# A change to a kernel

A Trainium2 kernel in raw Bass. Each change is traced through the code before it is run; then its result is given, and at the end why.

## The inputs

From the reference program:

~~~python
kernel_name = 'mk_gnn_resnorm_d1_gnn_r32_7b1ed2'
~~~

The reference program's inputs, by name, type and shape:

~~~text
x: float32 [50000, 160]
src: int32 [50000]
dst: int32 [50000]
edge_attr_16: float32 [50000, 16]
edge_attr_4: float32 [50000, 4]
node_vec1: float32 [50000, 1]
L0_gnn_Wfc1: float32 [16, 64]
L0_gnn_Wfc2: float32 [64, 192]
L0_gnn_Wsc0: float32 [64, 64]
L0_gnn_Wsc1: float32 [32, 32]
L0_gnn_Wl1_0: float32 [64, 64]
L0_gnn_Wl1_1: float32 [32, 32]
L0_gnn_Wl2_s: float32 [96, 64]
L0_gnn_Wl2_v: float32 [96, 32]
L0_gnn_Wa: float32 [96, 1]
~~~

## The kernel

This version passes the check below. Parts that the changes do not touch are left out, as marked.

~~~python
from contextlib import ExitStack
import concourse.bass as bass
from concourse import mybir
P = 128
F32 = mybir.dt.float32
I32 = mybir.dt.int32
ALU = mybir.AluOpType
ACT = mybir.ActivationFunctionType
AX_X = mybir.AxisListType.X
MUL0, MUL1 = 64, 32
VEC = 3 * MUL1
D = MUL0 + VEC
FC_IN, FC_H = 16, 64
HID = MUL0 + MUL1
BLOCK = 8
PAIRS = BLOCK // 2
QUAD = 4
GAT_RING = 4
SHA_RING = 6
AHEAD = 2
CONSTANTS = 20
STARTS = 44
GROUP = 4
RING = 4
X_RING = 6
PART = 6
LAST_GROUPS = 4
EPS = 1e-5
XW = 1 + D
G_TURNED = MUL1
G_SPREAD = MUL1 + XW
G_Q = 0, G_SPREAD + MUL0 + 1
G_X1 = G_Q[0] + MUL1, G_Q[1] + MUL1
G_A = G_X1[0] + VEC, G_SPREAD + MUL0
G_X0 = G_A[0] + 1
GW = 2 * (G_X1[1] - G_X1[0])
GATE, CNT, LABEL = 0, 1 + D, 2 + D
SW = 2 + D
AW = 3 + D
RCNT, GRA = SW, SW + 1
HALF = 64
WP = 60
WC_ROWS = 3
WINDOW = WC_ROWS * WP
Y_A = MUL1
Y_C = Y_A + 1 + D
YW = Y_C + 1 + MUL0
W_H = 0
W_W = W_H + 2 * P
W_E0 = W_W + 2 * P
W_E1 = W_E0 + P
W_YA = W_E1 + P
W_Y1 = W_YA + MUL1 + 1 + MUL0
W_SA = W_Y1 + VEC + 1 + MUL0
W_SB = W_SA + P
WC = W_SB + P
LAST = D - P
def gnn_kernel(nc, turned, spread, x_g, src_t, dst_t, dst_rows, sh_t, ea_t, weights, out):
    NP = turned.shape[0]
    T = src_t.shape[1]
    NB = T // BLOCK
    NQ = T // 2
    NS = T // QUAD
    NG = NP // (P * GROUP)
    NT = NP // P
    EP = T * P
    BASE = EP + WINDOW
    ROWS = NP + P
    EARLY = -(-RING * GROUP * WINDOW // (BLOCK * P))
    FILL = max(f for f in range(1, 9) if ROWS // P % f == 0)
    CH = 4
    assert NB > STARTS // 2 + X_RING + 2 and NG // RING > 2 and NG % 2 == 0 and T <= 512 and NT < CH * P
    inv8, inv32 = MUL0 ** -0.5, MUL1 ** -0.5
    inv96 = HID ** -0.5
    inv_fc = FC_H ** -0.5
    rows = nc.dram_tensor("rows", [BASE + ROWS, AW], F32, kind="Internal").ap()
    starts_dram = nc.dram_tensor("starts_dram", [CH * P], F32, kind="Internal").ap()
    with ExitStack() as ctx:
        def sb(name, shape, dt=F32):
            return ctx.enter_context(nc.sbuf_tensor(name, shape, dt))
        def sem(name):
            return ctx.enter_context(nc.semaphore(name))
        ps = ctx.enter_context(nc.psum_tensor("ps", [P, 8, 512], F32))
        wt = sb("wt", [P, WC])
        wy = sb("wy", [P, WC - W_YA])
        ident = sb("ident", [P, P])
        later_mask = sb("later_mask", [P, P])
# ... lines 88 to 102 left out
        wrong = sb("wrong", [P, 1])
# ... lines 104 to 128 left out
        qprod = sb("qprod", [P, QUAD, 3, MUL1])
        t_sb = sb("t_sb", [P, 2, 3, 2, P])
        h_sb = sb("h_sb", [P, 2, 2, P])
        e_sb = sb("e_sb", [P, 2, 4 * P])
        mid = sb("mid", [P, 2, 2, 2, 2, P])
        z = sb("z", [P, 2, 2, 1 + D])
        msg = sb("msg", [P, BLOCK, AW])
# ... lines 136 to 152 left out
        shift = sb("shift", [P, RING, GROUP])
        def scratch(tile, first, dims, dt=F32):
            flat = tile[:].rearrange("p g k w -> p (g k w)")[:, first:first + dims[0] * dims[1]]
            return flat.bitcast(dt).rearrange("p (a b) -> p a b", b=dims[1])
        below = scratch(fin, 0, (CH, T))
# ... lines 158 to 162 left out
        h_ps = ps[:, 0:2, 3 * P:4 * P]
        e_ps = ps[:, 2:4, :]
        w_ps = ps[:, 4:6, :]
        y_ps = [ps[:, n:n + 2, 0:YW] for n in (2, 6)]
        heads_ps = ps[:, 6:8, YW:YW + T // 2]
        wrong_ps = ps[0:1, 6, YW + T // 2:YW + T // 2 + 1]
        g_ps = ps[:, 7, 0:SW]
        xt_ps = ps[:, 0:2, :].rearrange("p c (k e) -> p (c k) e", e=P)
# ... lines 171 to 193 left out
        wy_ready = sem("wy_ready")
# ... lines 195 to 228 left out
        y_ready = [sem(f"y_ready{t}") for t in range(2)]
# ... lines 230 to 272 left out
        def edge_steps(step, between={}):
            for d in range(NS + 3):
                step(d)
                if d in between:
                    between[d]()
        def alive(d, behind):
            return 0 <= d - behind < NS
        def node_steps(engine, step):
            for g in range(NG + 8):
                step(g // RING, g % RING)
        def group_alive(i, b, behind):
            return not isinstance(i, int) or 0 <= RING * i + b - behind < NG
        def group_has(i, b, behind):
            return not isinstance(i, int) or RING * i + b - behind >= 0
        def groups(i, b, behind=0):
            return RING * i + (b - behind + 1)
        def side(h):
            return slice(h * HALF, h * HALF + WP)
        def block_rows(ap, first):
            return ap[bass.ds(first * P, P), :]
        @block.sync
        def _(sp):
# ... lines 295 to 298 left out
            sp.dma_start(srcs[:, 0:2 * BLOCK], src_t[:, 0:2 * BLOCK]).then_inc(srcs_in, 16)
            sp.dma_start(sh_all[:, first[0]], sh_t[:, first[0]]).then_inc(tables_in, 16)
            sp.dma_start(wt[:, 0:W_YA], weights[:, 0:W_YA]).then_inc(weights_in, 16)
            sp.dma_start(ea_all[:, first[1]], ea_t[:, first[1]]).then_inc(weights_in, 16)
            sp.dma_start(srcs[:, 2 * BLOCK:T], src_t[:, 2 * BLOCK:T]).then_inc(more_srcs_in, 16)
            sp.dma_start(wt[:, W_YA:WC], weights[:, W_YA:WC]).then_inc(more_weights_in, 16)
            sp.dma_start(dsts_i[:], dst_t).then_inc(dsts_in, 16)
            with nc.allow_non_contiguous_dma("one number of each tile of edges, once"):
# ... lines 307 to 312 left out
            def load_features(n):
                part = slice((2 + PART * n) * P, min(2 + PART * (n + 1), NB) * P)
                sp.dma_start(ea_all[:, part], ea_t[:, part]).then_inc(features_in[n], 16)
            sp.wait_ge(gathered[QUAD - 1], 16)
            sp.dma_start(sh_all[:, rest], sh_t[:, rest]).then_inc(sh_rest_in, 16)
            load_features(0)
            def store_messages(i):
                for half in range(2):
                    sp.wait_ge(msg_ready[1], PAIRS * i + (2 * half + 2))
                    sp.dma_start(
                        rows[bass.ds(i * (BLOCK * P) + half * (4 * P), 4 * P), :].rearrange(
                            "(p n) w -> p (n w)", n=4),
                        msg[:, 4 * half:4 * half + 4, :].rearrange("p n w -> p (n w)")
                    ).then_inc(messages_out[half], 16)
            def load_nodes(g):
                n = g % X_RING
                sp.dma_start(xin[:, n].rearrange("p k w -> p (k w)"), block_rows(x_g, g)
                             ).then_inc(x_in[n], 16)
# ... lines 331 to 363 left out
            with sp.If(is_general != 0):
                store_messages(NB - 1)
                for half in range(2):
                    sp.wait_ge(messages_out[half], 16 * NB)
                sp.wait_ge(pads_out, 16)
                sp.wait_ge(zeros_set, 2)
# ... lines 370 to 378 left out
                def load_tile(t):
                    sp.dma_start(g_msg[:], rows[bass.ds(t * P, P), :]).then_inc(g_loaded, 16)
                    sp.dma_start(g_dst[:], dst_rows[bass.ds(t * P, P)].partition_broadcast(P)
                                 ).then_inc(g_loaded, 16)
# ... lines 383 to 389 left out
            with sp.Else():
                for half in range(2):
                    sp.wait_ge(messages_out[half], 16 * EARLY)
                for b in range(RING):
                    load_windows(0, b)
                store_messages(NB - 1)
                for half in range(2):
                    sp.wait_ge(messages_out[half], 16 * NB)
                sp.wait_ge(pads_out, 16)
            def step(i, b):
                if group_alive(i, b, 0):
                    if group_has(i, b, RING):
                        load_windows(i, b)
                    if group_has(i, b, RING) and group_alive(i, b, RING - X_RING):
                        sp.wait_ge(pre_ready, groups(i, b, RING))
                        sp.wait_ge(ra_ready, groups(i, b, RING))
                        load_nodes(RING * (i - 1) + b + X_RING)
                if b % 2 == 1 and group_alive(i, b, 8) and RING * i + b - 8 < NG - LAST_GROUPS:
                    sp.wait_ge(fin_ready, groups(i, b, 8))
                    sp.dma_start(block_rows(out, i * (RING // 2) + (b - 9) // 2),
                                 fin[:, b - 1:b + 1].rearrange("p g k w -> p (g k w)")
                                 ).then_inc(stored[b // 2], 16)
# ... lines 412 to 419 left out
            for g in range(2):
                sp.wait_ge(fin_ready, NG - 2 + g)
                sp.wait_ge(last_fin_ready, 1 + g)
                sp.dma_start(block_rows(out, n)[:, g * half:(g + 1) * half],
                             fin[:, 2 * (n % 2) + g].rearrange("p k w -> p (k w)")
                             ).then_inc(stored[n % 2], 16)
# ... lines 426 to 428 left out
        def _(pool):
# ... lines 430 to 438 left out
            def more_constants():
                for ap, pattern, base, mult in (
                        (column[:], [[1, P]], 0, 0),
                        (tile_base[:], [[GROUP * P, NG], [P, 2]], 0, 0),
# ... lines 443 to 446 left out
                    nc.gpsimd.iota(ap.bitcast(I32), pattern=pattern, base=base,
                                   channel_multiplier=mult).then_inc(iotas_set, 1)
                pool.wait_ge(iotas_set, 6)
                nc.gpsimd.iota(tile_base[side(1), :].bitcast(I32),
# ... lines 451 to 462 left out
            def step(d):
                if not alive(d, 0):
                    return
                if d == 2 * BLOCK // QUAD:
                    pool.wait_ge(more_srcs_in, 16)
                for k in range(2):
                    slot = d % GAT_RING * 2 + k
                    if d >= GAT_RING:
                        pool.wait_ge(t_ready, 2 * (d - GAT_RING) + k + 1)
                    pool.sem_inc(gather_go, 1)
                    for t, of, first in ((0, turned, G_TURNED), (1, spread, G_SPREAD)):
                        tile = QUAD * d + 2 * k + t
                        pool.indirect_dma_start(
                            out=gat[:, slot, first:first + of.shape[1]], out_offset=None, in_=of,
                            in_offset=bass.IndirectOffsetOnAxis(ap=srcs[:, tile:tile + 1], axis=0)
                        ).then_inc(gathered[2 * slot + t], 16)
            def find_windows():
                pool.wait_ge(at_tile_i_ready, 1)
                for c in range(CH):
                    pool.indirect_dma_start(
                        out=picked[:, c, :], out_offset=None,
                        in_=dst_rows.rearrange("(t p) -> t p", p=P),
                        in_offset=bass.IndirectOffsetOnAxis(ap=at_tile_i[:, c:c + 1], axis=0)
                    ).then_inc(picked_in, 16)
            edge_steps(step, {CONSTANTS: more_constants, STARTS - 6: find_windows})
            pool.wait_ge(prepared, 1)
            with pool.If(pool.value_load(general_i[0:1, 0:1], min_val=0, max_val=1) != 0):
                with pool.Fori(0, T) as t:
# ... lines 491 to 493 left out
                    pool.indirect_dma_start(
                        out=rows, out_offset=bass.IndirectOffsetOnAxis(ap=g_row[:, 0:1], axis=0),
                        in_=g_sum[:], in_offset=None, compute_op=ALU.add).then_inc(g_added, 16)
            def step(i, b):
                b0, b3 = b % 2, (b - 3) % 2
                if group_alive(i, b, 0):
                    n = (RING * i + b) % X_RING
                    pool.wait_ge(x_in[n], 16 * ((RING * i + b) // X_RING + 1))
                    if group_has(i, b, 2):
                        pool.wait_ge(xt_ready, groups(i, b, 2))
                    nc.gpsimd.tensor_tensor(
                        xa[:, b0, GROUP, :].rearrange("p (k w) -> p k w", k=GROUP),
                        xin[:, n, :, 1 + P:XW],
                        xin[:, n, :, 0:1].broadcast_to([P, GROUP, LAST]), ALU.mult)
                    nc.gpsimd.tensor_tensor(
                        xa[:, b0, 0:GROUP, :], xin[:, n, :, 1:1 + P],
                        xin[:, n, :, 0:1].broadcast_to([P, GROUP, P]), ALU.mult
                    ).then_inc(xa_ready, 1)
                    pool.wait_ge(win_in[b], 16 * GROUP * (i + 1))
                    if group_has(i, b, 2):
                        pool.wait_ge(hot_ready, groups(i, b, 2))
                    nc.gpsimd.tensor_tensor(
                        lab[:, b0], win[:, b, :, :, LABEL],
                        tile_base[:, bass.ds((RING * i + b) * 2, 2)].unsqueeze(2)
                        .broadcast_to([P, 2, WC_ROWS]), ALU.subtract).then_inc(lab_ready, 1)
                if group_alive(i, b, 3):
                    slot = (b - 3) % RING
                    pool.wait_ge(agg_ready, groups(i, b, 3))
                    pool.wait_ge(pre_ready, groups(i, b, 3))
                    if group_has(i, b, 3 + RING):
                        pool.wait_ge(fin_ready, groups(i, b, 3 + RING))
                    nc.gpsimd.tensor_tensor(res[:, slot], agg[:, b3], pre[:, b3], ALU.add
                                            ).then_inc(res_ready, 1)
            node_steps(pool, step)
        @block.tensor
        def _(pe):
            pe.wait_ge(weights_in, 32)
            pe.wait_ge(consts_ready, 4)
            def first_layer(q):
                if q >= 1:
                    pe.wait_ge(h_out, 2 * q)
                    pe.wait_ge(t_out, 2 * q)
                if q % 2 == 0 and q // 2 >= 2 and (q // 2 - 2) % PART == 0:
                    pe.wait_ge(features_in[(q // 2 - 2) // PART], 16)
                for k in range(2):
                    half = slice(k * 4 * FC_IN, (k + 1) * 4 * FC_IN)
                    w = W_H + q % 2 * P
                    nc.tensor.matmul(h_ps[:, k], wt[half, w:w + P], eas[half, q // 2, :],
                                     start=True, stop=True)
            def turn(q, k):
                pe.wait_ge(q_ready, q + 1)
                slot = q % GAT_RING * 2 + k
                nc.tensor.transpose(t_ps[:, k, 0, :], gat[:, slot, G_X0:G_X0 + P], ident[:])
                for t in range(2):
                    last = nc.tensor.transpose(t_ps[:, k, 1 + t, :],
                                               gat[:, slot, G_Q[t]:G_Q[t] + P], ident[:])
                last.then_inc(t_ready, 1)
            def weigh(q):
                b = q % 2
                pe.wait_ge(t_out, 2 * q + 2)
                for t in range(2):
                    if q >= 2:
                        pe.wait_ge(msg_ready[t], 2 * (q - 2) + 1)
                    if q >= 1:
                        pe.wait_ge(e_out[t], q)
                    nc.tensor.matmul(e_ps[:, t, 2 * P:4 * P], wt[:, W_E1:W_E1 + P],
                                     t_sb[:, b, 1 + t].rearrange("p k e -> p (k e)"),
                                     start=True, stop=True)
                for t in range(2):
                    half = slice(t * MUL0, (t + 1) * MUL0)
                    last = nc.tensor.matmul(e_ps[:, t, 0:2 * P], wt[half, W_E0:W_E0 + P],
                                            t_sb[half, b, 0].rearrange("p k e -> p (k e)"),
                                            start=True, stop=True)
                last.then_inc(e_ready, 1)
                pe.wait_ge(h_out, 2 * q + 2)
                if q >= 1:
                    for t in range(2):
                        pe.wait_ge(mid_ready[t], q)
                for c in range(2):
                    w = W_W + c * P
                    for t in range(2):
                        half = slice(t * FC_H, (t + 1) * FC_H)
                        last = nc.tensor.matmul(w_ps[:, t, 2 * c * P:2 * (c + 1) * P],
                                                wt[half, w:w + P],
                                                h_sb[half, b].rearrange("p k e -> p (k e)"),
                                                start=True, stop=True)
                last.then_inc(w_ready, 1)
            def combine(q, k):
                p, y = 2 * q + k, y_ps[k]
                if p == 1:
                    pe.wait_ge(heads_out, 2)
                for t in range(2):
                    if p == 0:
                        pe.wait_ge(wy_ready, 8)
                    pe.wait_ge(mid_ready[t], q + 1)
                    if k == 0:
                        pe.wait_ge(e_out[t], min(q + 2, NS))
                    if q >= 1:
                        pe.wait_ge(msg_ready[t], p - 1)
                    nc.tensor.matmul(y[:, t, 0:W_Y1 - W_YA], mid[:, q % 2, t, 0, k, :],
                                     wy[:, 0:W_Y1 - W_YA], start=True, stop=True)
                    nc.tensor.matmul(y[:, t, W_Y1 - W_YA:YW], mid[:, q % 2, t, 1, k, :],
                                     wy[:, W_Y1 - W_YA:W_SA - W_YA],
                                     start=True, stop=True).then_inc(y_ready[t], 1)
            def step(d):
                if alive(d, 0):
                    first_layer(d)
                for k in range(2):
                    if alive(d, 0):
                        turn(d, k)
                    if alive(d, 3):
                        combine(d - 3, k)
                if alive(d, 1):
                    weigh(d - 1)
            def spread_heads():
                pe.wait_ge(heads_ready, 1)
                for n in range(2):
                    last = nc.tensor.matmul(heads_ps[:, n, :], ones[0:1, :],
                                            heads[:, n * (T // 2):(n + 1) * (T // 2)],
                                            start=True, stop=True)
                last.then_inc(heads_spread, 1)
                pe.wait_ge(wrong_ready, 1)
                nc.tensor.matmul(wrong_ps, wrong[:], ones[:, 0:1], start=True,
                                 stop=True).then_inc(wrong_summed, 1)
            edge_steps(step, {1: spread_heads})
            pe.wait_ge(prepared, 1)
            with pe.If(pe.value_load(general_i[0:1, 0:1], min_val=0, max_val=1) != 0):
                with pe.Fori(0, T) as t:
                    pe.wait_ge(g_same_ready, t + 1)
                    nc.tensor.matmul(g_ps, g_same[:], g_msg[:, 0:SW], start=True,
                                     stop=True).then_inc(g_summed, 1)
            def step(i, b):
                if group_alive(i, b, 0):
                    if group_has(i, b, 1):
                        pe.wait_ge(xt_out, groups(i, b, 1))
                    pe.wait_ge(xa_ready, groups(i, b))
                    for k in range(GROUP + 1):
                        last = nc.tensor.transpose(xt_ps[:, k, :], xa[:, b % 2, k, :], ident[:])
                    last.then_inc(xt_ready, 1)
                if group_alive(i, b, 1):
                    b1 = (b - 1) % 2
                    pe.wait_ge(hot_ready, groups(i, b, 1))
                    if group_has(i, b, 3):
                        pe.wait_ge(agg_ready, groups(i, b, 3))
                    for k in range(2):
                        for c in range(WC_ROWS):
                            for h in range(2):
                                last = nc.tensor.matmul(
                                    agg_ps[b1][:, 2 * h + k, 0:SW], hot[side(h), b1, k, c, :],
                                    win[side(h), (b - 1) % RING, k, c, 0:SW],
                                    start=c == 0, stop=c == WC_ROWS - 1)
                    last.then_inc(agg_done, 1)
                    pe.wait_ge(xt_out, groups(i, b, 1))
                    if group_has(i, b, 2):
                        pe.wait_ge(pre_ready, groups(i, b, 2))
                    for k in range(GROUP):
                        nc.tensor.matmul(sca_ps[:, k, :], xt[:, b1, k, :],
                                         wy[:, W_SA - W_YA:W_SB - W_YA], start=True, stop=True)
                    last = nc.tensor.matmul(scb_ps.rearrange("p k w -> p (k w)"),
                                            xt[:, b1, GROUP, :],
                                            wy[:, W_SB - W_YA:WC - W_YA], start=True, stop=True)
                    last.then_inc(sc_ready, 1)
            for t in range(2):
                pe.wait_ge(msg_ready[t], NQ)
            node_steps(pe, step)
        @block.scalar
        def _(act):
            act.wait_ge(consts_ready, 4)
            nc.scalar.activation(std[:, 0, 0:1], eps[:], ACT.Silu).then_inc(table_ready, 1)
            def take_turned(q, k):
                p, b = 2 * q + k, q % 2
                act.wait_ge(t_ready, p + 1)
                if q >= 2:
                    act.wait_ge(w_ready, q - 1)
                    act.wait_ge(e_ready, q - 1)
                nc.scalar.activation(h_sb[:, b, k, :], h_ps[:, k], ACT.Silu,
                                     scale=FC_IN ** -0.5).then_inc(h_out, 1)
                nc.scalar.activation(t_sb[:, b, :, k, :], t_ps[:, k], ACT.Copy).then_inc(t_out, 1)
            def take_second(q, k):
                p = 2 * q + k
                for t in range(2):
                    act.wait_ge(y_ready[t], p + 1)
                    if p >= 2:
                        act.wait_ge(msg_ready[t], p - 1)
                    nc.scalar.activation(z[:, k, t, 0:1 + MUL0], y_ps[k][:, t, Y_C:YW],
                                         ACT.Copy).then_inc(zc_ready[t], 1)
            def step(d):
                for k in range(2):
                    if alive(d, 0):
                        take_turned(d, k)
                    if alive(d, 3):
                        take_second(d - 3, k)
                if alive(d, 1):
                    q = d - 1
                    act.wait_ge(e_ready, q + 1)
                    for t in range(2):
                        if q >= 1:
                            act.wait_ge(mid_ready[t], q)
                        nc.scalar.activation(e_sb[:, t, :], e_ps[:, t], ACT.Copy
                                             ).then_inc(e_out[t], 1)
            edge_steps(step)
            def take_std(g):
                past = g % RING
                act.wait_ge(stats_ready, g + 1)
                if g >= RING:
                    act.wait_ge(rstd_ready, g + 1 - RING)
                else:
                    act.wait_ge(table_ready, 1)
                nc.scalar.activation(std[:, past], stats[:, past, :, 2], ACT.Sqrt,
                                     scale=1.0 / D, bias=eps[:, 0:1]).then_inc(std_ready, 1)
            def normalise(g, tiles):
                past = g % RING
                act.wait_ge(shift_ready, g + 1)
                if g >= RING:
                    act.wait_ge(stored[past // 2], 16 * (g // RING))
                for k in range(tiles):
                    last = nc.scalar.activation(fin[:, past, k, :], res[:, past, k, :],
                                                ACT.Identity, bias=shift[:, past, k:k + 1],
                                                scale=rstd[:, past, k:k + 1])
                last.then_inc(fin_ready, 1)
            def step(i, b):
                b0, old = b % 2, RING * i + b - 5
                if 0 <= old <= NG - LAST_GROUPS:
                    take_std(old)
                if old == NG - LAST_GROUPS:
                    take_std(old + 1)
                if group_alive(i, b, 0):
                    act.wait_ge(xt_ready, groups(i, b))
                    if group_has(i, b, 2):
                        act.wait_ge(sc_ready, groups(i, b, 2))
                    nc.scalar.activation(xt[:, b0, 0:GROUP].rearrange("p k e -> p (k e)"),
                                         ps[:, 0, :], ACT.Copy)
                    nc.scalar.activation(xt[:, b0, GROUP], xt_ps[:, GROUP, :], ACT.Copy
                                         ).then_inc(xt_out, 1)
                if group_alive(i, b, 2):
                    act.wait_ge(coef_ready, groups(i, b, 2))
                    if group_has(i, b, 4):
                        act.wait_ge(res_ready, groups(i, b, 4))
                    for k in range(GROUP):
                        last = nc.scalar.activation(agg[:, b0, k, :], agg_ps[b0][:, k, 1:1 + D],
                                                    ACT.Copy, scale=coef[:, b0, k:k + 1])
                    last.then_inc(agg_ready, 1)
                if 0 <= old < NG - LAST_GROUPS:
                    normalise(old, GROUP)
                elif old == NG - LAST_GROUPS:
                    take_std(old + 2)
                    normalise(old, GROUP)
                    normalise(old + 2, GROUP)
                    take_std(old + 3)
                    normalise(old + 3, GROUP // 2)
            node_steps(act, step)
        @block.vector
        def _(dve):
            dve.wait_ge(tables_in, 16)
            dve.wait_ge(consts_ready, 4)
            def slots(q):
                return slice(q % GAT_RING * 2, q % GAT_RING * 2 + 2)
            def prepare(q):
                ring = q % SHA_RING
# ... lines 753 to 761 left out
                nc.vector.tensor_tensor(
                    sha[:, ring].rearrange("p (k t) m -> p k t m", t=2),
                    shs[:, QUAD * q:QUAD * (q + 1), :].rearrange("p (k t) m -> p k t m", t=2),
                    a.broadcast_to([P, 2, 2, 4]), ALU.mult).then_inc(sha_ready, 1)
                tiles = gat[:, slots(q), :].rearrange("p k (t w) -> p (k t) w", t=2)
                if q >= 1:
                    dve.wait_ge(q_ready, q)
                dve.wait_ge(sha_ready, q + 1)
                nc.vector.tensor_tensor(
                    qprod[:],
                    tiles[:, :, G_X1[0]:G_X1[0] + VEC].rearrange("p t (m u) -> p t m u", m=3),
                    sha[:, ring, :, 1:4].unsqueeze(3).broadcast_to([P, QUAD, 3, MUL1]),
                    ALU.mult).then_inc(qprod_ready, 1)
                dve.wait_ge(qprod_ready, q + 1)
                nc.vector.tensor_reduce(tiles[:, :, G_Q[0]:G_Q[0] + MUL1],
                                        qprod[:].rearrange("p t m u -> p t u m"), AX_X,
                                        ALU.add).then_inc(q_ready, 1)
            def multiply(q, t):
                dve.wait_ge(w_ready, q + 1)
                dve.wait_ge(e_out[t], q + 1)
                if q >= 2:
                    dve.wait_ge(y_ready[t], 2 * (q - 2) + 2)
                nc.vector.tensor_tensor(
                    mid[:, q % 2, t].rearrange("p c k e -> p (c k e)"), w_ps[:, t], e_sb[:, t],
                    ALU.mult).then_inc(mid_ready[t], 1)
            def label(q):
                half = slice(q % 2 * QUAD, (q % 2 + 1) * QUAD)
                if q >= 2:
                    dve.wait_ge(messages_out[q % 2], 16 * (q // 2))
                nc.vector.tensor_copy(msg[:, half, LABEL], dsts[:, QUAD * q:QUAD * (q + 1)]
                                      ).then_inc(label_ready, 1)
            def finish(q, k):
                p, ring, y = 2 * q + k, q % SHA_RING, y_ps[k]
                for t in range(2):
                    n = 2 * k + t
                    dve.wait_ge(zc_ready[t], p + 1)
                    if p >= 2:
                        dve.wait_ge(msg_ready[t], p - 1)
                    nc.vector.tensor_tensor(
                        z[:, k, t, 1 + MUL0:].rearrange("p (m v) -> p m v", m=3),
                        y[:, t, 0:MUL1].unsqueeze(1).broadcast_to([P, 3, MUL1]),
                        sha[:, ring, n, 1:4].unsqueeze(2).broadcast_to([P, 3, MUL1]),
                        ALU.mult).then_inc(zb_ready[t], 1)
                    dve.wait_ge(zb_ready[t], p + 1)
                    nc.vector.scalar_tensor_tensor(
                        out=msg[:, q % 2 * QUAD + n, 0:1 + D], in0=y[:, t, Y_A:Y_C],
                        scalar=sha[:, ring, n, 0:1], in1=z[:, k, t, :],
                        op0=ALU.mult, op1=ALU.add).then_inc(msg_ready[t], 1)
            def step(d):
                if alive(d, 2):
                    multiply(d - 2, 0)
                if alive(d, 3):
                    label(d - 3)
                    finish(d - 3, 0)
                if alive(d, 2):
                    multiply(d - 2, 1)
                if alive(d, 3):
                    finish(d - 3, 1)
                if alive(d, -AHEAD):
                    prepare(d + AHEAD)
            def prepare_order():
                dve.wait_ge(order_in, 48)
                nc.vector.tensor_copy(heads[:], heads_i[:]).then_inc(heads_ready, 1)
                nc.vector.tensor_tensor(greater, seq[:, 0, :], seq[:, 1, :],
                                        ALU.is_gt).then_inc(greater_ready, 1)
                dve.wait_ge(greater_ready, 1)
                nc.vector.tensor_reduce(wrong[:], greater, AX_X, ALU.add
                                        ).then_inc(wrong_ready, 1)
            def take_heads():
                dve.wait_ge(heads_spread, 1)
                dve.wait_ge(wrong_summed, 1)
                nc.vector.tensor_copy(heads_all[:], heads_ps).then_inc(heads_out, 1)
                nc.vector.tensor_copy(wrong_sum[:], wrong_ps).then_inc(heads_out, 1)
            def prepare_tiles():
# ... lines 836 to 840 left out
                for c in range(CH):
                    last = nc.vector.tensor_scalar(below[:, c, :],
                                                   heads_all[:].rearrange("p n t -> p (n t)"),
                                                   bound[:, c:c + 1], None, ALU.is_lt)
                last.then_inc(below_ready, 1)
                dve.wait_ge(below_ready, 1)
# ... lines 847 to 853 left out
            def clear():
                nc.vector.memset(zeros[:], 0.0).then_inc(zeros_set, 1)
                nc.vector.memset(g_sum[:], 0.0).then_inc(zeros_set, 1)
            def prepare_starts():
                dve.wait_ge(picked_in, 16 * CH)
                nc.vector.tensor_tensor(picked_below, picked,
                                        bound[:].unsqueeze(2).broadcast_to([P, CH, P]),
                                        ALU.is_lt).then_inc(picked_below_ready, 1)
                dve.wait_ge(picked_below_ready, 1)
                nc.vector.tensor_reduce(in_tile[:], picked_below, AX_X, ALU.add
                                        ).then_inc(in_tile_ready, 1)
                dve.wait_ge(in_tile_ready, 1)
                nc.vector.scalar_tensor_tensor(out=starts[:], in0=at_tile[:], scalar=float(P),
                                               in1=in_tile[:], op0=ALU.mult, op1=ALU.add
                                               ).then_inc(starts_ready, 1)
            def prepare_flag():
# ... lines 870 to 876 left out
                dve.wait_ge(heads_out, 2)
                nc.vector.scalar_tensor_tensor(out=general[:], in0=widest[:],
                                               scalar=float(WINDOW), in1=wrong_sum[:],
                                               op0=ALU.is_gt, op1=ALU.add
                                               ).then_inc(over_ready, 1)
                dve.wait_ge(over_ready, 1)
                nc.vector.tensor_scalar(general[:], general[:], 1.0, None, ALU.min
                                        ).then_inc(general_ready, 1)
                nc.vector.tensor_tensor(moved_start[:], node_base[:], start_row[:, 0:NT],
                                        ALU.subtract).then_inc(moved_start_ready, 1)
                dve.wait_ge(general_ready, 1)
                nc.vector.tensor_copy(general_i[:], general[:])
                dve.wait_ge(moved_start_ready, 1)
                nc.vector.scalar_tensor_tensor(out=start_i[:], in0=moved_start[:],
                                               scalar=general[:, 0:1],
                                               in1=start_row[:, 0:NT], op0=ALU.mult, op1=ALU.add
                                               ).then_inc(prepared, 1)
            prepare(0)
            dve.wait_ge(more_weights_in, 16)
            nc.vector.tensor_scalar(wy[:, 0:W_Y1 - W_YA], wt[:, W_YA:W_Y1], inv_fc * inv8 * inv96,
                                    None, ALU.mult).then_inc(wy_ready, 1)
            nc.vector.tensor_scalar(wy[0:MUL1, W_Y1 - W_YA:W_SA - W_YA], wt[0:MUL1, W_Y1:W_SA],
                                    inv_fc * inv32 * inv96 * 3 ** -0.5, None,
                                    ALU.mult).then_inc(wy_ready, 1)
            for m in range(3):
                part = slice((m + 1) * MUL1, (m + 2) * MUL1)
                nc.vector.tensor_scalar(wy[part, W_Y1 - W_YA:W_SA - W_YA], wt[part, W_Y1:W_SA],
                                        inv_fc * inv32 * inv96, None,
                                        ALU.mult).then_inc(wy_ready, 1)
            nc.vector.tensor_scalar(wy[0:MUL0, W_SA - W_YA:W_SB - W_YA], wt[0:MUL0, W_SA:W_SB],
                                    inv8, None, ALU.mult).then_inc(wy_ready, 1)
            nc.vector.tensor_scalar(wy[MUL0:P, W_SA - W_YA:W_SB - W_YA], wt[MUL0:P, W_SA:W_SB],
                                    inv32, None, ALU.mult).then_inc(wy_ready, 1)
            nc.vector.tensor_scalar(wy[:, W_SB - W_YA:WC - W_YA], wt[:, W_SB:WC], inv32,
                                    None, ALU.mult).then_inc(wy_ready, 1)
            dve.wait_ge(dsts_in, 16)
            nc.vector.tensor_copy(dsts[:], dsts_i[:]).then_inc(dsts_ready, 1)
            dve.wait_ge(dsts_ready, 1)
            for q in range(1, AHEAD):
                prepare(q)
            edge_steps(step, {0: prepare_order, 1: take_heads, CONSTANTS + 2: prepare_tiles,
                              CONSTANTS + 4: clear, STARTS: prepare_starts,
                              STARTS + 10: prepare_flag})
            dve.wait_ge(prepared, 1)
            with dve.If(dve.value_load(general_i[0:1, 0:1], min_val=0, max_val=1) != 0):
                dve.wait_ge(mask_ready, 1)
                dve.wait_ge(zeros_set, 2)
                with dve.Fori(0, T) as t:
                    dve.wait_ge(g_loaded, 32 * t + 32)
                    nc.vector.tensor_scalar(g_same[:], g_dst[:], g_msg[:, LABEL:AW], None,
                                            ALU.is_equal).then_inc(g_same_ready, 1)
                    nc.vector.tensor_tensor(g_moved[:], g_spare[:], g_msg[:, LABEL:AW],
                                            ALU.subtract).then_inc(g_spare_ready, 1)
                    dve.wait_ge(g_same_ready, t + 1)
                    nc.vector.tensor_tensor(g_junk[:], g_same[:], later_mask[:], ALU.mult
                                            ).then_inc(g_later_ready, 1)
                    dve.wait_ge(g_later_ready, t + 1)
# ... lines 934 to 937 left out
                    nc.vector.tensor_scalar(g_moved[:], g_moved[:], g_later[:, 0:1],
                                            float(BASE), ALU.mult, ALU.add
                                            ).then_inc(g_offset_ready, 1)
                    dve.wait_ge(g_offset_ready, t + 1)
# ... lines 942 to 945 left out
            def take_stats(b, c):
                return nc.vector.bn_stats(
                    stats[:, b, 2 * c:2 * c + 2, :].rearrange("p k n -> p (k n)"),
                    res[:, b, 2 * c:2 * c + 2, :].rearrange("p k w -> p w k"))
            def finish_last():
                def whole_stats(g):
                    dve.wait_ge(res_ready, g + 1)
                    dve.wait_ge(shift_ready, g + 1 - RING)
                    take_stats(g % RING, 0)
                    take_stats(g % RING, 1).then_inc(stats_ready, 1)
                def take_shift(g):
                    past = g % RING
                    dve.wait_ge(std_ready, g + 1)
                    dve.wait_ge(fin_ready, g + 1 - RING)
                    nc.vector.reciprocal(rstd[:, past], std[:, past]).then_inc(rstd_ready, 1)
                    dve.wait_ge(rstd_ready, g + 1)
                    nc.vector.scalar_tensor_tensor(
                        out=shift[:, past], in0=stats[:, past, :, 1], scalar=-1.0,
                        in1=rstd[:, past], op0=ALU.mult, op1=ALU.mult
                    ).then_inc(shift_ready, 1)
                def normalise(g, first):
                    past = g % RING
                    dve.wait_ge(shift_ready, g + 1)
                    dve.wait_ge(stored[past // 2], 16 * (g // RING))
                    for k in range(first, GROUP):
                        last = nc.vector.tensor_scalar(
                            fin[:, past, k, :], res[:, past, k, :], rstd[:, past, k:k + 1],
                            shift[:, past, k:k + 1], ALU.mult, ALU.add)
                    last.then_inc(last_fin_ready, 1)
                whole_stats(NG - 2)
# ... lines 976 to 981 left out
            def step(i, b):
# ... lines 983 to 986 left out
                if group_alive(i, b, 2):
                    nodes = (RING * i + b - 2) % X_RING
                    g = groups(i, b, 2)
                    dve.wait_ge(agg_done, g)
                    nc.vector.tensor_scalar(cnt[:, b0], agg_ps[b0][:, :, CNT], 1.0, None,
                                            ALU.max).then_inc(cnt_ready, 1)
                    dve.wait_ge(sc_ready, g)
# ... lines 994 to 1008 left out
                if group_alive(i, b, 2):
                    dve.wait_ge(rcnt_ready, g)
                    nc.vector.tensor_tensor(ra[:, b0], agg_ps[b0][:, :, RCNT], xin[:, nodes, :, 0],
                                            ALU.mult).then_inc(ra_ready, 1)
                if group_alive(i, b, 4) and i * RING + b - 4 < NG - 2:
                    take_stats(b, 1).then_inc(stats_ready, 1)
                if group_alive(i, b, 2):
                    dve.wait_ge(ra_ready, g)
                    nc.vector.tensor_tensor(agg_ps[b0][:, :, GRA], agg_ps[b0][:, :, GATE],
                                            ra[:, b0], ALU.mult).then_inc(gra_ready, 1)
                if group_alive(i, b, 5) and i * RING + b - 5 < NG - 3:
                    dve.wait_ge(std_ready, groups(i, b, 5))
# ... lines 1021 to 1023 left out
                if group_alive(i, b, 2):
                    dve.wait_ge(gra_ready, g)
                    nc.vector.tensor_tensor(coef[:, b0], agg_ps[b0][:, :, GRA], ra[:, b0],
                                            ALU.mult).then_inc(coef_ready, 1)
                if group_alive(i, b, 0):
                    dve.wait_ge(lab_ready, groups(i, b))
# ... lines 1030 to 1035 left out
                        .broadcast_to([P, 2 * WC_ROWS, P]), ALU.is_equal).then_inc(hot_ready, 1)
                if group_alive(i, b, 5) and i * RING + b - 5 < NG - 3:
                    dve.wait_ge(rstd_ready, groups(i, b, 5))
                    nc.vector.scalar_tensor_tensor(
                        out=shift[:, past], in0=stats[:, past, :, 1], scalar=-1.0,
                        in1=rstd[:, past], op0=ALU.mult, op1=ALU.mult
                    ).then_inc(shift_ready, 1)
            node_steps(dve, step)
def pack_weights(np, Wfc1, Wfc2, Wsc0, Wsc1, Wl1_0, Wl1_1, Wl2_s, Wl2_v, Wa):
    w = np.zeros((P, WC), np.float32)
    for k in range(2):
        for q in range(2):
            for s in range(2):
                row = ((k * 2 + q) * 2 + s) * FC_IN
                col = W_H + q * P + s * FC_H
                w[row:row + FC_IN, col:col + FC_H] = Wfc1
    for s in range(2):
        half = slice(s * MUL0, (s + 1) * MUL0)
        rows = slice(s * FC_H, (s + 1) * FC_H)
        w[rows, W_W:W_W + P] = Wfc2[:, 0:P]
        col = W_W + P
        w[rows, col:col + MUL1] = Wfc2[:, P + MUL1:]
        for m in range(3):
            w[rows, col + (m + 1) * MUL1:col + (m + 2) * MUL1] = Wfc2[:, P:P + MUL1]
        for c in range(2):
            w[half, W_E0 + c * MUL0:W_E0 + (c + 1) * MUL0] = Wl1_0
    w[MUL0:P, W_YA:W_YA + MUL1] = Wl2_v[:MUL0]
    w[0:MUL0, W_YA + MUL1] = Wa[:MUL0, 0]
    w[0:MUL0, W_YA + MUL1 + 1:W_Y1] = Wl2_s[:MUL0]
    for m in range(3):
        part = slice((m + 1) * MUL1, (m + 2) * MUL1)
        w[part, W_E1 + part.start:W_E1 + part.stop] = Wl1_1
        w[part, W_Y1 + m * MUL1:W_Y1 + (m + 1) * MUL1] = Wl2_v[MUL0:]
    w[0:MUL1, W_E1:W_E1 + MUL1] = Wl1_1
    w[0:MUL1, W_Y1 + VEC] = Wa[MUL0:, 0]
    w[0:MUL1, W_Y1 + VEC + 1:W_SA] = Wl2_s[MUL0:]
    w[0:MUL0, W_SA:W_SA + MUL0] = Wsc0
    for n in range(2):
        part = slice(MUL0 + n * MUL1, MUL0 + (n + 1) * MUL1)
        w[part, W_SA + part.start:W_SA + part.stop] = Wsc1
    for n in range(4):
        part = slice(n * MUL1, (n + 1) * MUL1)
        w[part, W_SB + part.start:W_SB + part.stop] = Wsc1
    return w
def by_component(v):
    return v.reshape(-1, MUL1, 3).transpose(0, 2, 1).reshape(-1, VEC)
def unpack(out):
    out = out.reshape(-1, P, 2 * GROUP, D).transpose(0, 2, 1, 3).reshape(-1, D).copy()
    out[:, MUL0:] = out[:, MUL0:].reshape(-1, 3, MUL1).transpose(0, 2, 1).reshape(-1, VEC)
    return out
def kernel(x, src, dst, edge_attr_16, edge_attr_4, node_vec1, **weights):
    import numpy as np
    import concourse.bacc as bacc
    from concourse.bass_utils import run_bass_kernel_spmd
    x, src, dst, ea, sh, a = (np.asarray(v) for v in
                              (x, src, dst, edge_attr_16, edge_attr_4, node_vec1))
    named = {k.removeprefix("L0_gnn_"): np.asarray(v) for k, v in weights.items()}
    N, E = x.shape[0], src.shape[0]
    NP = (N // (2 * GROUP * P) + 1) * 2 * GROUP * P
    T = -(-E // (BLOCK * P)) * BLOCK
    EP = T * P
    def rows(v, n, fill=0):
        return np.concatenate([v, np.full((n - v.shape[0],) + v.shape[1:], fill, v.dtype)])
    def tiles(v):
        v = v.reshape(T // 4, P, 4, -1).transpose(1, 0, 2, 3)
        return np.ascontiguousarray(v).reshape(P, -1)
    def by_group(v, n):
        return np.ascontiguousarray(v.reshape(-1, n, P, v.shape[1]).transpose(0, 2, 1, 3)
                                    ).reshape(v.shape[0] // n, -1)
    dst_p = rows(dst, EP, NP - 1)
    x0, x1 = x[:, :MUL0], by_component(x[:, MUL0:])
    gap = np.zeros((N, MUL1), x.dtype)
    arrays = {
        "turned": rows(np.concatenate([x1, a, x0], 1), NP),
        "spread": rows(np.concatenate([x0, a, gap, x1], 1), NP),
        "x_g": by_group(rows(np.concatenate([a, x0, x1], 1), NP), GROUP),
        "src_t": tiles(rows(src, EP)),
        "dst_t": tiles(dst_p),
        "dst_rows": rows(dst, EP + P, NP - 1),
        "sh_t": tiles(rows(sh, EP)),
        "ea_t": np.ascontiguousarray(
            rows(ea, EP).reshape(T // BLOCK, 2, P, 2, 2, FC_IN).transpose(3, 1, 4, 5, 0, 2)
        ).reshape(P, T // BLOCK * P),
        "weights": pack_weights(np, **named),
    }
    nc = bacc.Bacc("TRN2", target_bir_lowering=False, num_devices=1)
    args = [nc.dram_tensor(name, v.shape, mybir.dt.from_np(v.dtype), kind="ExternalInput").ap()
            for name, v in arrays.items()]
    out = nc.dram_tensor("out", (NP // (2 * GROUP), 2 * GROUP * D), F32, kind="ExternalOutput").ap()
# ... lines 1125 to 1128 left out
~~~

## The check

Each version is built for the chip and then run in the instruction-level simulator with its race detector on. The run must end, and the outputs must be finite and agree with the reference within bounds. A version can fail by a data race, a semaphore race, a deadlock, NaN or inf, wrong values, a read of memory that it has not written, or a refusal by the build. The simulator fills memory that was never written with NaN and refuses most reads of bytes that still belong to an earlier tile.

## Change 1, to the kernel above

~~~diff
--- before.py
+++ after.py
@@ -592,8 +592,13 @@
                         pe.wait_ge(msg_ready[t], p - 1)
                     nc.tensor.matmul(y[:, t, 0:W_Y1 - W_YA], mid[:, q % 2, t, 0, k, :],
                                      wy[:, 0:W_Y1 - W_YA], start=True, stop=True)
-                    nc.tensor.matmul(y[:, t, W_Y1 - W_YA:YW], mid[:, q % 2, t, 1, k, :],
-                                     wy[:, W_Y1 - W_YA:W_SA - W_YA],
+                first = W_Y1 - W_YA
+                split = first + 2 * MUL1
+                for t, rows, cols in ((0, slice(0, HALF), slice(split, YW)),
+                                      (1, slice(HALF, P), slice(first, split)),
+                                      (1, slice(0, HALF), slice(split, YW)),
+                                      (0, slice(HALF, P), slice(first, split))):
+                    nc.tensor.matmul(y[:, t, cols], mid[rows, q % 2, t, 1, k, :], wy[rows, cols],
                                      start=True, stop=True).then_inc(y_ready[t], 1)
             def step(d):
                 if alive(d, 0):
@@ -672,7 +677,7 @@
             def take_second(q, k):
                 p = 2 * q + k
                 for t in range(2):
-                    act.wait_ge(y_ready[t], p + 1)
+                    act.wait_ge(y_ready[t], 2 * (p + 1))
                     if p >= 2:
                         act.wait_ge(msg_ready[t], p - 1)
                     nc.scalar.activation(z[:, k, t, 0:1 + MUL0], y_ps[k][:, t, Y_C:YW],
@@ -780,7 +785,7 @@
                 dve.wait_ge(w_ready, q + 1)
                 dve.wait_ge(e_out[t], q + 1)
                 if q >= 2:
-                    dve.wait_ge(y_ready[t], 2 * (q - 2) + 2)
+                    dve.wait_ge(y_ready[t], 2 * (2 * (q - 2) + 2))
                 nc.vector.tensor_tensor(
                     mid[:, q % 2, t].rearrange("p c k e -> p (c k e)"), w_ps[:, t], e_sb[:, t],
                     ALU.mult).then_inc(mid_ready[t], 1)
@@ -1064,8 +1069,9 @@
     w[0:MUL0, W_YA + MUL1 + 1:W_Y1] = Wl2_s[:MUL0]
     for m in range(3):
         part = slice((m + 1) * MUL1, (m + 2) * MUL1)
-        w[part, W_E1 + part.start:W_E1 + part.stop] = Wl1_1
-        w[part, W_Y1 + m * MUL1:W_Y1 + (m + 1) * MUL1] = Wl2_v[MUL0:]
+        made = slice(((m + 1) % 3 + 1) * MUL1, ((m + 1) % 3 + 2) * MUL1)
+        w[part, W_E1 + made.start:W_E1 + made.stop] = Wl1_1
+        w[made, W_Y1 + m * MUL1:W_Y1 + (m + 1) * MUL1] = Wl2_v[MUL0:]
     w[0:MUL1, W_E1:W_E1 + MUL1] = Wl1_1
     w[0:MUL1, W_Y1 + VEC] = Wa[MUL0:, 0]
     w[0:MUL1, W_Y1 + VEC + 1:W_SA] = Wl2_s[MUL0:]
~~~

### Trace

1. The diff, in order.
 - `combine`: the 128-row second matmul per `t` becomes four 64-row matmuls with `rows`/`cols` slices, after the loop over `t`. They touch `y_ps[k]` (banks 2,3 or 6,7), `mid`, `wy` and `y_ready[t]`.
 - `take_second`: the wait on `y_ready[t]` is doubled.
 - `multiply`: the wait on `y_ready[t]` is doubled.
 - `pack_weights`: blocks of `W_E1` and `W_Y1` move to rows/columns `made`.

2. Column numbers. `W_Y1 - W_YA` = 32+1+64 = 97. D = 160, `Y_A` = 32, `Y_C` = 193, `YW` = 258. `W_SA - W_YA` = 97+96+1+64 = 258, which equals `YW`, so one `cols` slice can index both `y` and `wy`. `first` = 97 and `split` = 97+64 = 161. The slices are 97:161 (64 columns) and 161:258 (97 columns). With 0:97 from the first matmul, all 258 columns of each bank are written, and no column twice.

3. Do the halves lose any product? In the new packing, m=0 gives `made` = ((1%3)+1)*32 = 64:96, m=1 gives 96:128, m=2 gives ((3%3)+1)*32 = 32:64. `w[made, W_Y1 + m*MUL1...]` places rows 64:96 at columns 97:129, rows 96:128 at 129:161, and rows 32:64 at 161:193. Rows 0:32 keep `Wa` and `Wl2_s` at 193:258. So rows 64:128 are nonzero only in 97:161, and rows 0:64 only in 161:258. The four matmuls cover (t=0, low), (t=1, high), (t=1, low), (t=0, high). Nothing is dropped, and no sum across two matmuls is needed.

4. Does `mid` carry component m at `made`? `w[part, W_E1 + made.start:...] = Wl1_1` takes input component m from rows `part` and gives output rows `made`. The stationary operand is `wt[:, W_E1:W_E1 + P]`, so its columns are output partitions. The three radial factor blocks in `W_W + P` for (m+1)*32 are all `Wfc2[:, P:P + MUL1]`, so the permutation meets the same factor. The `wy` scaling is `inv_fc * inv32 * inv96` for all three row blocks above 32. Rows 0:32 are not moved and keep their own 3**-0.5. The final columns still have component m at 97+32m, as `finish` and `by_component` expect. The three `made` blocks are distinct, so no block is overwritten. Values agree.

5. Are the new operands written? The eight increments of `wy_ready` are 1+1+3+2+1, and `pe.wait_ge(wy_ready, 8)` stands in the first loop at p = 0, before the four new matmuls. `mid_ready[t] >= q+1` is awaited for both `t` in that loop. Operands start at partition 0 or 64 in both `mid` and `wy`, with K = 64, M = 128 and N at most 97 fp32, inside one bank. The form is already that of the `e_ps` and `w_ps` matmuls. `rows` is local to `combine`, whose body does not use the DRAM `rows`. These points are legal.

6. Semaphore values. `y_ready[0]` gets one increment from the first matmul of the list and one from the fourth; `y_ready[1]` from the second and third. After p = 0 each is 2, after p = 1 each is 4, after p = 2*NS-1 each is 4*NS. `take_second` waits 2, 4, ..., 2(p+1), so both parts are done. All increments come from the tensor queue, where the Trainium skill states matmuls complete in program order. The earlier 0:97 matmul is therefore complete too. `multiply` at q=2 waits 4, the full count of combine(0,0) and combine(0,1); at a middle q=10 it waits 36 = 4*9, which is combine(8,1) done. `finish` reads `y` only behind `zc_ready[t]`, itself behind the doubled wait. No other printed line waits on `y_ready`; omitted lines are not judged.

7. Can the later `t=0` increment close a cycle? The list now needs `mid_ready[1]` before either bank finishes. `multiply(q,1)` is in the vector step q+2, ahead of `finish(q,0)` in step q+3. `multiply(q,1)` needs `y_ready[1]` only from q-2. `e_out[1] >= q+2` comes from scalar step q+2, before `take_second(q,0)` in step q+3. The wait `msg_ready[t] >= p-1` asks for p-2, whose y is already issued. For the last q, `min(q + 2, NS)` bounds the count. No cycle.

8. Do flags or reuse spoil stored data? Each new matmul has `start=True, stop=True`. `first_mm` clears bits over the bank, not data, and no group here accumulates, so the 0:97 part survives. Reuse of banks 2,3 by `weigh(q)` waits `msg_ready[t] >= 2*(q-2)+1`, which sits behind the full y count of combine(q-2,0). Closed.

9. Do two row tiles meet in one bank? In k=0 the order is low→bank 2, high→bank 3, low→bank 3, high→bank 2. The second and third hit bank 3 back to back from different row tiles. The Trainium skill (PSUM) says such writes may collide at the same time, needing synchronisation, and there is no wait between them. The old code had each 64-row tile hold its own bank. How closely do they come? The third uses the row group of the first, which streams 97 columns; the second streams 64 and starts about 4 ns after the first. At one column per cycle the second has streamed before the third may enter. The fourth (bank 2) follows the third, which follows the first in its own row group, so bank 2 is also separated. This rests on stream lengths, not on a semaphore. The columns, 97:161 against 161:258, do not overlap, so as byte accesses there is no race. A checker that treats row tiles as unordered per bank would object.

10. Weighing. Values, counts, legality and liveness close. The riskiest access is the t=1 low matmul right after the t=1 high one in the same bank. It is closed only by the row-group occupancy of the 97-column t=0 low matmul and by disjoint `cols`. That possible bank conflict is the only fault left. The forecast is a pass, with a data race or bank conflict as the main alternative.

Verdict before the run: it passes the check (chance of passing: 60 in 100).

### Result

The version failed with a data race.

~~~text
PsumBankConflict: PSUM bank conflict (core 0): PE WRITE(ps) and the earlier PE WRITE(ps) both use PSUM bank 3, partitions 0-31, and nothing orders them: the earlier instruction is PE instruction #52 and engine PE is only synchronized with PE instructions through #39. PSUM collision: two Tensor Engine matmuls from different row tiles (stationary operands at SBUF partitions 64 and 0, tiling mode 64x128) write the same PSUM bank quadrant (partitions 0-127 and 0-127) without ordering. The PE array runs different row tiles of one tiling mode concurrently; on trn2 this is NRT error 1004 (PSUM_COLLISION) at 4 or more fp32 columns per matmul and silently wrong sums at 1-2 columns.
Prior Instruction I-6550 :  PE Matmult out=[dt.float32@ps_set+1633:[[4096, 128], [1, 64]]] in=[dt.float32@wy_set+32993:[[514, 64], [1, 64]], dt.float32@mid_set+131840:[[2048, 64], [1, 128]]] start_tensor_calc=True stop_tensor_calc=True tile_size=(64, 128) tile_position=(64, 0)  update:S[y_ready1]++1
Current Instruction I-6551 :  PE Matmult out=[dt.float32@ps_set+1697:[[4096, 128], [1, 97]]] in=[dt.float32@wy_set+161:[[514, 64], [1, 97]], dt.float32@mid_set+768:[[2048, 64], [1, 128]]] start_tensor_calc=True stop_tensor_calc=True tile_size=(64, 128) tile_position=(0, 0)  update:S[y_ready1]++1
~~~

## Trying a fix

Step 9 found it: instruction #52 (rows 64:128, `first:split`) and I-6551 (rows 0:64, `split:YW`) write bank 3 unordered; synchronization ends at #39. Bank 2 has the same fault. Each bank's second row tile needs a completion wait, `y_ready[t]` at `2 * p + 1`.

~~~diff
--- before.py
+++ after.py
@@ -599,4 +599,6 @@
                                       (1, slice(0, HALF), slice(split, YW)),
                                       (0, slice(HALF, P), slice(first, split))):
+                    if rows.start != t * HALF:
+                        pe.wait_ge(y_ready[t], 2 * p + 1)
                     nc.tensor.matmul(y[:, t, cols], mid[rows, q % 2, t, 1, k, :], wy[rows, cols],
                                      start=True, stop=True).then_inc(y_ready[t], 1)
~~~

Before each bank's second row tile, `y_ready[t]` holds `2 * p` from earlier pairs plus one from its first tile, so `2 * p + 1` proves that tile complete and cannot block. Both banks are covered, and consumers still wait for `2 * (p + 1)`. In `edge_steps`, reuse of banks 2, 3, 6 and 7 sits behind `msg_ready`, `e_out` or `heads_out`. The remaining risk is another fault that the early stop hid, in values or in left-out lines; it looks small. Chance of passing: 90 in 100.

The patched version passed the check.

The pass confirms that ordering the row tiles by completion removes the reported conflict and that no further fault shows in the check; the patched version was not run on a chip. It cures the fault. It forbids overlap between the two row tiles of each bank and keeps the four-matmul split and the packing. The two waits were not tested apart, so the need for the one on bank 2 is not proven by a run.

## Why change 1 failed

The deciding rule is in the Trainium skill (PSUM): different row tiles of one tiling mode may not write one PSUM bank × quadrant without ordering, and disjoint columns do not help. Before the change, `combine` wrote each bank with 128-row matmuls alone, so no row tiles met there. Both pieces are wider than the 4 columns from which error 1004 was measured, so on a chip the pair can end in that error if the two writes meet.

The trace in hindsight. Step 9 found the exact pair and named the absent wait, then closed it by "This rests on stream lengths, not on a semaphore." It assumed that the 97-column `t=0` low matmul holds back the next low-tile matmul until the 64-column high tile has finished writing. The rule asks software for synchronisation here, and an estimate of stream times does not supply it. The list order and the start partitions settle the case before the run.

Step 9's claim that bank 2 "is also separated" rests on the same guess: its high tile comes fourth, after the low tile that came first, with no wait. By the same rule that pair is unordered too; the message does not name it, and the patched version orders it as well.

Step 5 took legality from the form of the `e_ps` and `w_ps` matmuls. Those were protected because `half` and the bank both follow `t`, so each row tile had its own bank. Step 10 then ranked a rule already known to be broken below a pass. The counts in steps 2 and 6 and the absence of a cycle in step 7 hold.

To carry over. When a full-height matmul is split into row tiles, list each tile's start partition, tiling mode, PSUM bank and output quadrants; two different row tiles of one tiling mode in one bank × quadrant need a real ordering, and neither disjoint columns nor estimated stream times supply it.
